# Rework of the kernel tail: output projection of the two head groups, tail PSUM bank assignment, and the order of the first U evacuation

A Trainium2 kernel in raw Bass, reviewed for correctness before it was run.

## The reference

~~~python
import numpy as np
import jax
import jax.numpy as jnp
def _softmax(x, axis=-1):
    return jax.nn.softmax(x, axis=axis)
def _gelu(x):
    return jax.nn.gelu(x, approximate=True)
def _silu(x):
    return jax.nn.silu(x)
def _sigmoid(x):
    return jax.nn.sigmoid(x)
def _layernorm(x, axis=-1, eps=1e-05):
    m = jnp.mean(x, axis=axis, keepdims=True)
    v = jnp.var(x, axis=axis, keepdims=True)
    return (x - m) / jnp.sqrt(v + eps)
def _scatter_add(tgt, idx, src, axis=0):
    return tgt.at[idx].add(src)
def _segment_sum(src, seg, n):
    return jax.ops.segment_sum(src, seg, n)
kernel_name = 'mk_adj_preln_d1_adj_r2_3db841'
def setup_inputs(seed: int=0):
    np.random.seed(seed)
    _w = jnp.asarray
    def _rec_inputs():
        import jax
        import jax.numpy as jnp
        _gk = jax.random.key(seed)
        x = -0.001547 + 1.001 * jax.random.normal(jax.random.fold_in(_gk, 1), (512, 128), jnp.float32)
        _a = jax.random.bernoulli(jax.random.fold_in(_gk, 2), 0.00390625, (512, 512))
        _a = jnp.logical_or(_a, jnp.swapaxes(_a, -1, -2))
        _a = jnp.logical_or(_a, jnp.eye(512, dtype=bool))
        adj = _a.astype(jnp.int32)
        return (x, adj)
    x, adj = _rec_inputs()
    def _L0_gnn_setup():
        import jax, jax.numpy as jnp
        import numpy as np
        BT, BN, D, H = (512, 512, 128, 8)
        DH = D // H
        key = jax.random.key(seed)
        ks = jax.random.split(key, 16)
        s = 1.0 / np.sqrt(D)
        return {'h_target': jax.random.normal(ks[0], (BT, D), jnp.float32), 'h_neigh': jax.random.normal(ks[1], (BN, D), jnp.float32), 'adjacency': jax.random.randint(ks[2], (BT, BN), 0, 2, jnp.int32), 'edge_types': jax.random.randint(ks[3], (BT, BN), 0, 2, jnp.int32), 'Wq': jax.random.normal(ks[4], (D, D), jnp.float32) * s, 'bq': jnp.zeros((D,), jnp.float32), 'Wk': jax.random.normal(ks[5], (D, D), jnp.float32) * s, 'bk': jnp.zeros((D,), jnp.float32), 'Wv': jax.random.normal(ks[6], (D, D), jnp.float32) * s, 'bv': jnp.zeros((D,), jnp.float32), 'Wo': jax.random.normal(ks[7], (D, D), jnp.float32) * s, 'bo': jnp.zeros((D,), jnp.float32), 'E': jax.random.normal(ks[8], (2, D), jnp.float32)}
    _L0_gnn_all = _L0_gnn_setup()
    _L0_gnn_in = {k: v for k, v in _L0_gnn_all.items() if k in ('h_neigh', 'Wq', 'bq', 'Wk', 'bk', 'Wv', 'bv', 'Wo', 'bo', 'E')}
    del _L0_gnn_all
    return {'x': x, 'adj': adj, 'L0_gnn_h_neigh': _L0_gnn_in['h_neigh'], 'L0_gnn_Wq': _L0_gnn_in['Wq'], 'L0_gnn_bq': _L0_gnn_in['bq'], 'L0_gnn_Wk': _L0_gnn_in['Wk'], 'L0_gnn_bk': _L0_gnn_in['bk'], 'L0_gnn_Wv': _L0_gnn_in['Wv'], 'L0_gnn_bv': _L0_gnn_in['bv'], 'L0_gnn_Wo': _L0_gnn_in['Wo'], 'L0_gnn_bo': _L0_gnn_in['bo'], 'L0_gnn_E': _L0_gnn_in['E']}
def reference(x, adj, L0_gnn_h_neigh, L0_gnn_Wq, L0_gnn_bq, L0_gnn_Wk, L0_gnn_bk, L0_gnn_Wv, L0_gnn_bv, L0_gnn_Wo, L0_gnn_bo, L0_gnn_E):
    import jax
    import jax.numpy as jnp
    def _L0_gnn_ref(h_target, h_neigh, adjacency, edge_types, Wq, bq, Wk, bk, Wv, bv, Wo, bo, E):
        import jax, jax.numpy as jnp
        import numpy as np
        BT, BN, D, H = (512, 512, 128, 8)
        DH = D // H
        Bt, d = h_target.shape
        Bn = h_neigh.shape[0]
        msg = h_neigh[None, :, :] + E[edge_types]
        q = (h_target @ Wq.T + bq).reshape(Bt, H, DH)
        k = (msg @ Wk.T + bk).reshape(Bt, Bn, H, DH)
        v = (msg @ Wv.T + bv).reshape(Bt, Bn, H, DH)
        scores = jnp.einsum('bhd,bnhd->bhn', q, k) / np.sqrt(DH).astype(np.float32)
        mask = adjacency[:, None, :] == 0
        scores = jnp.where(mask, jnp.float32(-1000000000.0), scores)
        attn = jax.nn.softmax(scores, axis=-1)
        attn = jnp.where(mask, jnp.float32(0.0), attn)
        out = jnp.einsum('bhn,bnhd->bhd', attn, v).reshape(Bt, d)
        return out @ Wo.T + bo
    h = jnp.maximum(_layernorm(x, axis=-1), 0.0)
    x = x + _L0_gnn_ref(h, L0_gnn_h_neigh, adj, adj, L0_gnn_Wq, L0_gnn_bq, L0_gnn_Wk, L0_gnn_bk, L0_gnn_Wv, L0_gnn_bv, L0_gnn_Wo, L0_gnn_bo, L0_gnn_E)
    return x
_drawn_inputs = setup_inputs
def setup_inputs(seed=0):
    import zlib
    import numpy as np
    out = dict(_drawn_inputs(seed))
    spreads = {'L0_gnn_bq': (0.0, 0.368),
     'L0_gnn_bk': (0.0, 0.8),
     'L0_gnn_bv': (0.0, 0.1),
     'L0_gnn_bo': (0.0, 0.1)}
    factors = {}
    for name, (base, spread) in spreads.items():
        noise = np.random.default_rng([zlib.crc32(name.encode()), seed]).standard_normal(out[name].shape)
        drawn = base * np.exp(spread * noise) if base else spread * noise
        out[name] = jnp.asarray(drawn.astype(out[name].dtype))
    for name, factor in factors.items():
        out[name] = (out[name] * factor).astype(out[name].dtype)
    return out
~~~

## The kernel before

This version passed the check below.

~~~python
from contextlib import ExitStack
import concourse.bass as bass
from concourse import mybir
B, N, D, H = 512, 512, 128, 8
DH = D // H
P = 128
BT, NT = B // P, N // P
PARTS = 3
Q_SLOTS = (0, 1, 2, 0, 1, 0)
K_SLOTS = (2, 1, 0, 1, 0, 0)
Q_PLACES = (0, 1, 2)
K_PLACES = (2, 1, 0)
SLOT_RUNS = ((0, 3), (3, 2), (5, 1))
PICKED = 2
PAIR_ROWS = DH * len(Q_SLOTS)
MAX_ROWS = 2
STACK = PAIR_ROWS + MAX_ROWS
G = 2
HG = H // G
CT = P // HG
MASKED = -(2.0**30)
FLOOR = -(2.0**29)
TINY = 1e-30
EPS = 1e-5
A_BANKS = (0, 1, 7)
A_AHEAD = 8
B_BANKS = (2, 3, 4)
ACC_BANK, MAX_BANK, MISC_BANK = 5, 6, 7
PV_AT = H * NT - A_AHEAD
K_BANKS, Q_BANKS, HT_BANK, WARM_BANK, V_BANK = (0, 1), (2, 5), 3, 6, 7
PICK_BANKS = {"k": (4, 6), "q": (1, 3)}
POOL_TILE = 2
PIECES = ((0, 3), (3, BT - 3))
HALVES = 2
HB = B // HALVES
TAIL_ACC, TAIL_SUMS, TAIL_SPREAD, TAIL_OUT = (5, 0), (1, 6), (7, 2), (3, 4)
WARM_UP = 9
KEEP_WARM = 1
DVE_MASKED = H * NT - A_AHEAD
def gnn_kernel(nc, x_in, adj_b, adj_n, pack_k, pack_w, bias_rows, out):
    f32, bf16, i32 = mybir.dt.float32, mybir.dt.bfloat16, mybir.dt.int32
    ACT = mybir.ActivationFunctionType
    ALU = mybir.AluOpType
    ctx = ExitStack()
    with ctx:
        def sb(name, shape, dt=f32):
            return ctx.enter_context(nc.sbuf_tensor(name, shape, dt))
        def sem(name):
            return ctx.enter_context(nc.semaphore(name))
        part_dram = {
            "q": nc.dram_tensor("q_parts_dram", (PARTS, D, B), bf16, kind="Internal").ap(),
            "k": nc.dram_tensor("k_parts_dram", (PARTS, D, N), bf16, kind="Internal").ap(),
        }
        xt = sb("xt", [P, BT, D])
        xn = sb("xn", [P, BT, D])
        stats = sb("stats", [P, BT, 6])
        mean_var = sb("mean_var", [P, BT, 2])
        std = sb("std", [P, BT])
        rstd = sb("rstd", [P, BT])
        eps = sb("eps", [P, 1])
        warm = sb("warm", [P, 1])
        warm2 = sb("warm2", [P, 1])
        hT = sb("hT", [P, B])
        pk = sb("pk", [P, N + D + 4])
        hnT, wkT = pk[:, 0:N], pk[:, N:N + D]
        bq_col, bk_col, e1_col = (pk[:, N + D + i:N + D + i + 1] for i in range(3))
        pw = sb("pw", [P, 4 * D])
        wqT, wvT = pw[:, 0:D], pw[:, D:2 * D]
        brow = sb("brow", [P, 2 * D])
        bv_row, bo_row = brow[:, 0:D], brow[:, D:2 * D]
        msgT = sb("msgT", [P, N])
        parts = {"q": sb("q_parts", [P, PARTS, B], bf16), "k": sb("k_parts", [P, PARTS, N], bf16)}
        QS = sb("QS", [P, H, B], bf16)
        KS = sb("KS", [P, H, N], bf16)
        adj_b_sb = sb("adj_b_sb", [P, BT * N], i32)
        adj_n_sb = sb("adj_n_sb", [P, NT * B], i32)
        mask_b = sb("mask_b", [P, BT, N], bf16)
        mask_n = sb("mask_n", [P, NT, B], bf16)
        V = sb("V", [P, NT, H, CT])
        masked_scores = sb("masked_scores", [P, len(A_BANKS), N], bf16)
        masked_n = sb("masked_n", [P, H * NT - DVE_MASKED, B])
        row_max = sb("row_max", [P, H, BT])
        max_parts = sb("max_parts", [P, H, BT, MAX_ROWS], bf16)
        prob = sb("prob", [P, H, NT, B])
        ident = sb("ident", [P, P])
        ident16 = sb("ident16", [P, P], bf16)
        minus16 = sb("minus16", [P, P], bf16)
        warm_up = sb("warm_up", [P, 512], bf16)
        pick = {"q": sb("q_pick", [P, PARTS, PICKED, PAIR_ROWS], bf16),
                "k": sb("k_pick", [P, PARTS, PICKED, PAIR_ROWS], bf16)}
        pick_sum = sb("pick_sum", [P, HG])
        U = sb("U", [P, G, B])
        recip = sb("recip", [P, G, BT * HG])
        tiny = sb("tiny", [P, 1])
        ctxT = sb("ctxT", [P, G, B])
        resid = sb("resid", [P, BT, D])
        partial = sb("partial", [P, BT, D])
        y = sb("y", [P, BT, D])
        ps = ctx.enter_context(nc.psum_tensor("ps", [P, 8, 512], f32))
        x_loaded, pk_loaded, pw_loaded, rows_loaded = (
            sem("x_loaded"), sem("pk_loaded"), sem("pw_loaded"), sem("rows_loaded"))
        adj_b_loaded, adj_n_loaded = sem("adj_b_loaded"), sem("adj_n_loaded")
        part_written = {"q": sem("q_part_written"), "k": sem("k_part_written")}
        stacked = {"q": sem("q_stacked"), "k": sem("k_stacked")}
        stored = [sem(f"stored{i}") for i in range(HALVES)]
        eps_set, idents_zero, idents_ready, pick_ready, ones_ready = (
            sem("eps_set"), sem("idents_zero"), sem("idents_ready"), sem("pick_ready"), sem("ones_ready"))
        msg_ready, stats_ready, mean_ready, std_ready, rstd_ready, xn_ready = (
            sem("msg_ready"), sem("stats_ready"), sem("mean_ready"), sem("std_ready"), sem("rstd_ready"),
            sem("xn_ready"))
        xT_ready, hT_ready = sem("xT_ready"), sem("hT_ready")
        projected = {"q": sem("q_projected"), "k": sem("k_projected")}
        part_ready = {"q": sem("q_part_ready"), "k": sem("k_part_ready")}
        part_taken = {"q": sem("q_part_taken"), "k": sem("k_part_taken")}
        half_ready = {"q": sem("q_half_ready"), "k": sem("k_half_ready")}
        half_taken = {"q": sem("q_half_taken"), "k": sem("k_half_taken")}
        picked = {"q": sem("q_picked"), "k": sem("k_picked")}
        pick_placed = {"q": sem("q_pick_placed"), "k": sem("k_pick_placed")}
        warm_set, picks_zero, picks_set = sem("warm_set"), sem("picks_zero"), sem("picks_set")
        v_projected, v_ready = sem("v_projected"), sem("v_ready")
        mask_b_ready, mask_n_ready, mask_b_pool_ready, mask_n_pool_ready = (
            sem("mask_b_ready"), sem("mask_n_ready"), sem("mask_b_pool_ready"), sem("mask_n_pool_ready"))
        masked_ready = sem("masked_ready")
        scores_b, max_found, high_ready, max_split, max_turned, max_placed = (
            sem("scores_b"), sem("max_found"), sem("high_ready"), sem("max_split"), sem("max_turned"),
            sem("max_placed"))
        scores_n, exp_done, pv_done, u_ready = sem("scores_n"), sem("exp_done"), sem("pv_done"), sem("u_ready")
        sums_turned, tiny_ready, recip_ready, recip_spread, ctx_ready = (
            sem("sums_turned"), sem("tiny_ready"), sem("recip_ready"), sem("recip_spread"), sem("ctx_ready"))
        out_projected, resid_ready, partial_ready, y_ready = (
            sem("out_projected"), sem("resid_ready"), sem("partial_ready"), sem("y_ready"))
        block = ctx.enter_context(nc.Block())
        @block.sync
        def _(sp):
            sp.dma_start(xt[:, :, :], x_in).then_inc(x_loaded, 16)
            sp.dma_start(pw[:, :], pack_w).then_inc(pw_loaded, 16)
            for name in ("k", "q"):
                sp.wait_ge(part_ready[name], PARTS)
                sp.wait_ge(half_ready[name], PARTS)
                sp.dma_start(part_dram[name].rearrange("s f b -> f s b"), parts[name][:, :, :]).then_inc(
                    part_written[name], 16)
            for name, stack, slots, places in (("k", KS, K_SLOTS, K_PLACES), ("q", QS, Q_SLOTS, Q_PLACES)):
                sp.wait_ge(part_written[name], 16)
                rows = part_dram[name].rearrange("s (d h) b -> (s d) h b", h=H)
                for slot, length in SLOT_RUNS:
                    place = places[slots[slot]]
                    sp.dma_start(stack[DH * slot:DH * (slot + length), PICKED:H, :],
                                 rows[DH * place:DH * (place + length), PICKED:H, :]).then_inc(stacked[name], 16)
            sp.wait_ge(y_ready, 1)
            sp.dma_start(out[:, 0:PIECES[0][1] * D], y[:, 0:PIECES[0][1], :]).then_inc(stored[0], 16)
            sp.wait_ge(stored[0], 16)
        @block.gpsimd
        def _(pool):
            nc.gpsimd.memset(eps[:, :], EPS).then_inc(eps_set, 1)
            nc.gpsimd.memset(ident[:, :], 0.0)
            nc.gpsimd.memset(ident16[:, :], 0.0)
            nc.gpsimd.memset(minus16[:, :], 0.0)
            nc.gpsimd.memset(pick_sum[:, :], 0.0).then_inc(idents_zero, 1)
            pool.wait_ge(idents_zero, 1)
            for m, value in ((ident16, 1.0), (ident, 1.0), (minus16, -1.0)):
                nc.gpsimd.affine_select(out=m[:, :], in_=m[:, :], compare_op=ALU.not_equal, fill=value, base=0,
                                        pattern=[[-1, P]], channel_multiplier=1).then_inc(idents_ready, 1)
            nc.gpsimd.affine_select(out=pick_sum[:, :], in_=pick_sum[:, :], compare_op=ALU.not_equal, fill=1.0,
                                    base=-DH, pattern=[[-CT, HG]], channel_multiplier=1).then_inc(pick_ready, 1)
            nc.gpsimd.memset(V[:, :, :, :], 1.0).then_inc(ones_ready, 1)
            nc.gpsimd.memset(tiny[:, :], TINY).then_inc(tiny_ready, 1)
            pool.wait_ge(tiny_ready, 1)
            for j in range(HG):
                nc.gpsimd.memset(tiny[j * CT:j * CT + DH, :], 0.0).then_inc(tiny_ready, 1)
            pool.wait_ge(ones_ready, 1)
            nc.gpsimd.memset(KS[PAIR_ROWS:STACK, :, :], 1.0).then_inc(ones_ready, 1)
            pool.wait_ge(ones_ready, 2)
            pool.wait_ge(x_loaded, 16)
            pool.wait_ge(rows_loaded, 16)
            nc.gpsimd.tensor_tensor(resid[:, :, :], xt[:, :, :],
                                    bo_row.rearrange("p (t c) -> p t c", t=1).to_broadcast([P, BT, D]),
                                    ALU.add).then_inc(resid_ready, 1)
            pool.wait_ge(adj_b_loaded, 16)
            pool.wait_ge(resid_ready, 1)
            for t in range(POOL_TILE, BT):
                nc.gpsimd.tensor_scalar(mask_b[:, t, :], adj_b_sb[:, t * N:(t + 1) * N], 0.0, MASKED,
                                        ALU.is_equal, ALU.mult).then_inc(mask_b_pool_ready, 1)
            pool.wait_ge(adj_n_loaded, 16)
            for t in range(POOL_TILE, NT):
                nc.gpsimd.tensor_scalar(mask_n[:, t, :], adj_n_sb[:, t * B:(t + 1) * B], 0.0, MASKED,
                                        ALU.is_equal, ALU.mult).then_inc(mask_n_pool_ready, 1)
            for h in range(H):
                pool.wait_ge(max_found, (h + 1) * BT)
                nc.gpsimd.tensor_copy(max_parts[:, h, :, 0], row_max[:, h, :]).then_inc(high_ready, 1)
                pool.wait_ge(high_ready, h + 1)
                nc.gpsimd.tensor_tensor(max_parts[:, h, :, 1], row_max[:, h, :], max_parts[:, h, :, 0],
                                        ALU.subtract).then_inc(max_split, 1)
        @block.scalar
        def _(act):
            act.dma_start(pk[:, :], pack_k).then_inc(pk_loaded, 16)
            act.dma_start(brow[:, :], bias_rows.to_broadcast([P, 2 * D])).then_inc(rows_loaded, 16)
            act.dma_start(adj_b_sb[:, :], adj_b).then_inc(adj_b_loaded, 16)
            act.dma_start(adj_n_sb[:, :], adj_n).then_inc(adj_n_loaded, 16)
            act.wait_ge(eps_set, 1)
            nc.scalar.activation(warm[:, :], eps[:, :], ACT.Sqrt)
            def take_part(name, bank, bias, place, n):
                if n == 0:
                    act.wait_ge(projected[name], 1)
                else:
                    act.wait_ge(part_taken[name], n)
                nc.scalar.activation(parts[name][:, place, 0:HB], ps[:, bank, 0:HB], ACT.Identity,
                                     bias=bias).then_inc(part_ready[name], 1)
            def place_stack(name, stack, h):
                act.wait_ge(picked[name], h + 1)
                nc.scalar.activation(stack[0:PAIR_ROWS, h, :], ps[0:PAIR_ROWS, PICK_BANKS[name][h], :],
                                     ACT.Copy).then_inc(pick_placed[name], 1)
            act.wait_ge(mean_ready, 1)
            nc.scalar.activation(std[:, :], mean_var[:, :, 1], ACT.Sqrt, bias=eps[:, :]).then_inc(std_ready, 1)
            for n in range(PARTS):
                take_part("k", K_BANKS[0], bk_col, K_PLACES[n], n)
            for n in range(PARTS):
                take_part("q", Q_BANKS[0], bq_col, Q_PLACES[n], n)
                if n == 0:
                    place_stack("k", KS, 0)
            place_stack("q", QS, 0)
            place_stack("q", QS, 1)
            nc.scalar.activation(warm2[:, :], eps[:, :], ACT.Exp)
            def place_max(h):
                act.wait_ge(max_turned, h + 1)
                nc.scalar.activation(QS[PAIR_ROWS:STACK, h, :], ps[PAIR_ROWS:STACK, MAX_BANK, :],
                                     ACT.Copy).then_inc(max_placed, 1)
            place_max(0)
            for h in range(H):
                for t in range(NT):
                    k = h * NT + t
                    if k < DVE_MASKED:
                        act.wait_ge(scores_n, k + 1)
                        scores = ps[:, B_BANKS[k % len(B_BANKS)], :]
                    else:
                        act.wait_ge(masked_ready, k + 1 - DVE_MASKED)
                        scores = masked_n[:, k - DVE_MASKED, :]
                    nc.scalar.activation(prob[:, h, t, :], scores, ACT.Exp, scale=DH ** -0.5).then_inc(exp_done, 1)
                    if t == 1 and h + 1 < H:
                        place_max(h + 1)
                    if k == PV_AT + NT - 1:
                        act.wait_ge(pv_done, 1)
                        act.wait_ge(tiny_ready, 1 + HG)
                        nc.scalar.activation(U[:, 0, :], ps[:, ACC_BANK, :], ACT.Identity,
                                             bias=tiny[:, :]).then_inc(u_ready, 1)
            for i, (first, tiles) in enumerate(PIECES):
                act.wait_ge(pv_done, 2 + i)
                nc.scalar.activation(U[:, 1, first * P:(first + tiles) * P], ps[:, TAIL_ACC[i], 0:tiles * P],
                                     ACT.Identity, bias=tiny[:, :]).then_inc(u_ready, 1)
            act.wait_ge(y_ready, 2)
            act.dma_start(out[:, PIECES[1][0] * D:BT * D], y[:, PIECES[1][0]:BT, :]).then_inc(stored[1], 16)
            act.wait_ge(stored[1], 16)
        @block.vector
        def _(dve):
            nc.vector.memset(warm_up[:, :], 1.0).then_inc(warm_set, 1)
            nc.vector.memset(pick["q"][:, :, :, :], 0.0).then_inc(picks_zero, 1)
            nc.vector.memset(pick["k"][:, :, :, :], 0.0).then_inc(picks_zero, 1)
            dve.wait_ge(picks_zero, 2)
            dve.wait_ge(idents_ready, 1)
            by_head = ident16[:, :].rearrange("p (d h) -> p h d", h=H)
            for name, slots in (("q", Q_SLOTS), ("k", K_SLOTS)):
                for slot in range(len(slots)):
                    last = nc.vector.tensor_copy(
                        pick[name][:, slots[slot], :, DH * slot:DH * (slot + 1)], by_head[:, 0:PICKED, :])
            last.then_inc(picks_set, 1)
            dve.wait_ge(x_loaded, 16)
            for t in range(BT):
                last = nc.vector.bn_stats(stats[:, t, :], xt[:, t, :])
            last.then_inc(stats_ready, 1)
            dve.wait_ge(stats_ready, 1)
            for t in range(BT):
                last = nc.vector.bn_aggr(mean_var[:, t, :], stats[:, t, :])
            last.then_inc(mean_ready, 1)
            dve.wait_ge(pk_loaded, 16)
            nc.vector.tensor_scalar(msgT[:, :], hnT, e1_col, None, ALU.add).then_inc(msg_ready, 1)
            dve.wait_ge(std_ready, 1)
            nc.vector.reciprocal(rstd[:, :], std[:, :]).then_inc(rstd_ready, 1)
            dve.wait_ge(mean_ready, 1)
            dve.wait_ge(rstd_ready, 1)
            for t in range(BT):
                nc.vector.tensor_scalar(xn[:, t, :], xt[:, t, :], mean_var[:, t, 0:1], rstd[:, t:t + 1],
                                        ALU.subtract, ALU.mult).then_inc(xn_ready, 1)
            def take_part(name, bank, bias, place, n):
                if n == 0:
                    dve.wait_ge(projected[name], 2)
                else:
                    dve.wait_ge(half_taken[name], n)
                nc.vector.tensor_scalar(parts[name][:, place, HB:B], ps[:, bank, 0:HB], bias, None,
                                        ALU.add).then_inc(half_ready[name], 1)
            def place_v(t):
                nc.vector.tensor_tensor(
                    V[:, t, :, 0:DH], ps[:, V_BANK, t * D:(t + 1) * D].rearrange("p (h d) -> p h d", h=H),
                    bv_row.rearrange("p (h d) -> p h d", h=H), ALU.add).then_inc(v_ready, 1)
            take_part("k", K_BANKS[1], bk_col, K_PLACES[0], 0)
            dve.wait_ge(xT_ready, 1)
            nc.vector.tensor_scalar(hT[:, :], ps[:, HT_BANK, :], 0.0, None, ALU.max).then_inc(hT_ready, 1)
            take_part("k", K_BANKS[1], bk_col, K_PLACES[1], 1)
            dve.wait_ge(adj_b_loaded, 16)
            nc.vector.tensor_scalar(mask_b[:, 0:POOL_TILE, :],
                                    adj_b_sb[:, 0:POOL_TILE * N].rearrange("p (t n) -> p t n", n=N), 0.0, MASKED,
                                    ALU.is_equal, ALU.mult).then_inc(mask_b_ready, 1)
            take_part("k", K_BANKS[1], bk_col, K_PLACES[2], 2)
            dve.wait_ge(v_projected, 2)
            dve.wait_ge(ones_ready, 1)
            dve.wait_ge(rows_loaded, 16)
            for n in range(PARTS):
                take_part("q", Q_BANKS[1], bq_col, Q_PLACES[n], n)
                place_v(n)
            place_v(NT - 1)
            dve.wait_ge(picked["k"], PICKED)
            nc.vector.tensor_copy(KS[0:PAIR_ROWS, 1, :], ps[0:PAIR_ROWS, PICK_BANKS["k"][1], :]).then_inc(
                pick_placed["k"], 1)
            dve.wait_ge(adj_n_loaded, 16)
            nc.vector.tensor_scalar(mask_n[:, 0:POOL_TILE, :],
                                    adj_n_sb[:, 0:POOL_TILE * B].rearrange("p (t b) -> p t b", b=B), 0.0,
                                    MASKED, ALU.is_equal, ALU.mult).then_inc(mask_n_ready, 1)
            dve.wait_ge(mask_b_ready, 1)
            for h in range(H):
                for t in range(BT):
                    k = h * BT + t
                    if h == 0 and t >= POOL_TILE:
                        dve.wait_ge(mask_b_pool_ready, t + 1 - POOL_TILE)
                    dve.wait_ge(scores_b, k + 1)
                    nc.vector.tensor_tensor_reduce(
                        out=masked_scores[:, k % len(A_BANKS), :], in0=ps[:, A_BANKS[k % len(A_BANKS)], :], in1=mask_b[:, t, :],
                        scale=1.0, scalar=FLOOR, op0=ALU.add, op1=ALU.max,
                        accum_out=row_max[:, h, t:t + 1]).then_inc(max_found, 1)
            def invert_sums(step, bank, g, first, tiles):
                at = slice(first * HG, (first + tiles) * HG)
                dve.wait_ge(sums_turned, step + 1)
                nc.vector.reciprocal(recip[:, g, at], ps[:, bank, at]).then_inc(recip_ready, 1)
            def normalise(step, bank, g, first, tiles):
                at = slice(first * P, (first + tiles) * P)
                dve.wait_ge(recip_spread, step + 1)
                nc.vector.tensor_tensor(ctxT[:, g, at], ps[:, bank, at], U[:, g, at], ALU.mult).then_inc(ctx_ready, 1)
            def mask_scores(k):
                dve.wait_ge(scores_n, k + 1)
                nc.vector.tensor_tensor(masked_n[:, k - DVE_MASKED, :], ps[:, B_BANKS[k % len(B_BANKS)], :],
                                        mask_n[:, k % NT, :], ALU.add).then_inc(masked_ready, 1)
            for k in range(DVE_MASKED, H * NT - 1):
                mask_scores(k)
            invert_sums(0, MISC_BANK, 0, 0, BT)
            mask_scores(H * NT - 1)
            normalise(0, MISC_BANK, 0, 0, BT)
            invert_sums(1, TAIL_SUMS[0], 1, *PIECES[0])
            dve.wait_ge(out_projected, 1)
            dve.wait_ge(resid_ready, 1)
            nc.vector.tensor_tensor(partial[:, :, :], ps[:, MISC_BANK, :].rearrange("p (t c) -> p t c", t=BT),
                                    resid[:, :, :], ALU.add).then_inc(partial_ready, 1)
            def finish(i):
                tiles = slice(PIECES[i][0], sum(PIECES[i]))
                dve.wait_ge(out_projected, 2 + i)
                nc.vector.tensor_tensor(y[:, tiles, :],
                                        ps[:, TAIL_OUT[i], :].rearrange("p (t c) -> p t c", t=BT)[:, tiles, :],
                                        partial[:, tiles, :], ALU.add).then_inc(y_ready, 1)
            normalise(1, TAIL_SPREAD[0], 1, *PIECES[0])
            invert_sums(2, TAIL_SUMS[1], 1, *PIECES[1])
            dve.wait_ge(partial_ready, 1)
            finish(0)
            normalise(2, TAIL_SPREAD[1], 1, *PIECES[1])
            finish(1)
        @block.tensor
        def _(pe):
            pe.wait_ge(warm_set, 1)
            for _ in range(WARM_UP):
                nc.tensor.matmul(ps[:, WARM_BANK, :], warm_up[:, 0:P], warm_up[:, :], start=True, stop=True)
            pe.wait_ge(idents_ready, 3)
            def take_away(name, banks, place, n):
                for i, ready, taken in ((0, part_ready, part_taken), (1, half_ready, half_taken)):
                    pe.wait_ge(ready[name], n + 1)
                    nc.tensor.matmul(ps[:, banks[i], 0:HB], minus16[:, :],
                                     parts[name][:, place, i * HB:(i + 1) * HB], start=False, stop=n == PARTS - 2,
                                     skip_group_check=True).then_inc(taken[name], 1)
            def project(name, banks, weights, operand):
                for i in range(HALVES):
                    nc.tensor.matmul(ps[:, banks[i], 0:HB], weights, operand[:, i * HB:(i + 1) * HB], start=True,
                                     stop=False, skip_group_check=True).then_inc(projected[name], 1)
            def pick_heads(name, places, h, n):
                last = nc.tensor.matmul(ps[0:PAIR_ROWS, PICK_BANKS[name][h], :], pick[name][:, n, h, :],
                                        parts[name][:, places[n], :], start=n == 0, stop=n == PARTS - 1)
                if n == PARTS - 1:
                    last.then_inc(picked[name], 1)
            pe.wait_ge(msg_ready, 1)
            project("k", K_BANKS, wkT, msgT)
            for t in range(BT):
                pe.wait_ge(xn_ready, t + 1)
                last = nc.tensor.transpose(ps[:, HT_BANK, t * P:(t + 1) * P], xn[:, t, :], ident[:, :])
            last.then_inc(xT_ready, 1)
            pe.wait_ge(pw_loaded, 16)
            def project_v(tiles):
                for t in tiles:
                    last = nc.tensor.matmul(ps[:, V_BANK, t * D:(t + 1) * D], msgT[:, t * P:(t + 1) * P], wvT,
                                            start=True, stop=True)
                last.then_inc(v_projected, 1)
            project_v((0, 1))
            take_away("k", K_BANKS, K_PLACES[0], 0)
            project_v((2, 3))
            pe.wait_ge(hT_ready, 1)
            project("q", Q_BANKS, wqT, hT)
            take_away("k", K_BANKS, K_PLACES[1], 1)
            pe.wait_ge(picks_set, 1)
            pe.wait_ge(part_ready["k"], PARTS)
            pe.wait_ge(half_ready["k"], PARTS)
            for n in range(PARTS):
                pick_heads("k", K_PLACES, 0, n)
            take_away("q", Q_BANKS, Q_PLACES[0], 0)
            for n in range(PARTS):
                pick_heads("k", K_PLACES, 1, n)
            take_away("q", Q_BANKS, Q_PLACES[1], 1)
            pe.wait_ge(part_ready["q"], PARTS)
            pe.wait_ge(half_ready["q"], PARTS)
            for h in range(PICKED):
                for n in range(PARTS):
                    pick_heads("q", Q_PLACES, h, n)
            def score_by_target(h, t):
                k = h * BT + t
                if A_BANKS[k % len(A_BANKS)] == V_BANK:
                    pe.wait_ge(v_ready, NT)
                if k >= len(A_BANKS):
                    pe.wait_ge(max_found, k + 1 - len(A_BANKS))
                nc.tensor.matmul(ps[:, A_BANKS[k % len(A_BANKS)], :], QS[0:PAIR_ROWS, h, t * P:(t + 1) * P],
                                 KS[0:PAIR_ROWS, h, :], start=True, stop=True).then_inc(scores_b, 1)
            def turn_max(h):
                pe.wait_ge(max_split, h + 1)
                if h >= 1:
                    pe.wait_ge(max_placed, h)
                for t in range(BT):
                    last = nc.tensor.matmul(ps[PAIR_ROWS:STACK, MAX_BANK, t * P:(t + 1) * P], max_parts[:, h, t, :],
                                            minus16[:, :], start=True, stop=True)
                last.then_inc(max_turned, 1)
            def score_by_neighbour(h, t):
                k = h * NT + t
                bank = ps[:, B_BANKS[k % len(B_BANKS)], :]
                before = k - len(B_BANKS)
                if before >= DVE_MASKED:
                    pe.wait_ge(masked_ready, before + 1 - DVE_MASKED)
                elif before >= 0:
                    pe.wait_ge(exp_done, before + 1)
                if k < DVE_MASKED:
                    if k == 0:
                        pe.wait_ge(mask_n_ready, 1)
                    if POOL_TILE <= k < NT:
                        pe.wait_ge(mask_n_pool_ready, k + 1 - POOL_TILE)
                    nc.tensor.matmul(bank, ident16[:, :], mask_n[:, t, :], start=True, stop=False)
                if t == 0:
                    pe.wait_ge(max_placed, h + 1)
                nc.tensor.matmul(bank, KS[0:STACK, h, t * P:(t + 1) * P], QS[0:STACK, h, :], start=k >= DVE_MASKED,
                                 stop=True).then_inc(scores_n, 1)
            def first_product_with_v(t):
                pe.wait_ge(exp_done, (HG - 1) * NT + t + 1)
                for j in range(HG):
                    last = nc.tensor.matmul(ps[j * CT:(j + 1) * CT, ACC_BANK, :], V[:, t, j, :], prob[:, j, t, :],
                                            start=t == 0, stop=t == NT - 1, tile_position=(0, j * CT))
                if t == NT - 1:
                    last.then_inc(pv_done, 1)
            def last_product_with_v(i, t):
                pe.wait_ge(exp_done, (H - 1) * NT + t + 1)
                first, tiles = PIECES[i]
                for j in range(HG):
                    last = nc.tensor.matmul(ps[j * CT:(j + 1) * CT, TAIL_ACC[i], 0:tiles * P], V[:, t, HG + j, :],
                                            prob[:, HG + j, t, first * P:(first + tiles) * P], start=t == 0,
                                            stop=t == NT - 1, tile_position=(0, j * CT))
                if t == NT - 1:
                    last.then_inc(pv_done, 1)
            def turn_sums(step, bank, g, first, tiles):
                pe.wait_ge(u_ready, step + 1)
                for t in range(first, first + tiles):
                    last = nc.tensor.matmul(ps[:, bank, t * HG:(t + 1) * HG], U[:, g, t * P:(t + 1) * P],
                                            pick_sum[:, :], start=True, stop=True)
                last.then_inc(sums_turned, 1)
            def spread_recip(step, bank, g, first, tiles):
                pe.wait_ge(recip_ready, step + 1)
                for t in range(first, first + tiles):
                    for j in range(HG):
                        last = nc.tensor.matmul(
                            ps[j * CT:(j + 1) * CT, bank, t * P:(t + 1) * P],
                            recip[:, g, t * HG + j:t * HG + j + 1].to_broadcast([P, CT]), ident[:, :],
                            start=True, stop=True, tile_position=(0, j * CT))
                last.then_inc(recip_spread, 1)
            def project_out(step, bank, g, first, tiles):
                pe.wait_ge(ctx_ready, step + 1)
                for t in range(first, first + tiles):
                    last = nc.tensor.matmul(ps[:, bank, t * D:(t + 1) * D], ctxT[:, g, t * P:(t + 1) * P],
                                            pw[:, (2 + g) * D:(3 + g) * D], start=True, stop=True)
                last.then_inc(out_projected, 1)
            pe.wait_ge(pick_placed["k"], 1)
            pe.wait_ge(pick_placed["q"], 1)
            for k in range(A_AHEAD):
                if k == BT:
                    pe.wait_ge(pick_placed["k"], PICKED)
                    pe.wait_ge(pick_placed["q"], PICKED)
                score_by_target(k // BT, k % BT)
                if k == BT + 2:
                    turn_max(0)
                for _ in range(KEEP_WARM):
                    nc.tensor.matmul(ps[:, ACC_BANK, :], ident16[:, :], warm_up[:, :], start=True, stop=True)
            pe.wait_ge(ones_ready, 2)
            pe.wait_ge(pick_ready, 1)
            pe.wait_ge(v_ready, NT)
            for k in range((H - 1) * NT):
                if k + A_AHEAD == PICKED * BT:
                    pe.wait_ge(stacked["k"], 16 * len(SLOT_RUNS))
                    pe.wait_ge(stacked["q"], 16 * len(SLOT_RUNS))
                if k + A_AHEAD < H * BT:
                    score_by_target((k + A_AHEAD) // BT, (k + A_AHEAD) % BT)
                score_by_neighbour(k // NT, k % NT)
                if k % NT == NT - 2 and k // NT + 1 < H:
                    turn_max(k // NT + 1)
                if k >= PV_AT:
                    first_product_with_v(k - PV_AT)
            pe.wait_ge(max_found, H * BT)
            score_by_neighbour(H - 1, 0)
            score_by_neighbour(H - 1, 1)
            score_by_neighbour(H - 1, 2)
            turn_sums(0, MISC_BANK, 0, 0, BT)
            last_product_with_v(0, 0)
            score_by_neighbour(H - 1, 3)
            spread_recip(0, MISC_BANK, 0, 0, BT)
            last_product_with_v(0, 1)
            last_product_with_v(0, 2)
            last_product_with_v(0, 3)
            project_out(0, MISC_BANK, 0, 0, BT)
            last_product_with_v(1, 0)
            pe.wait_ge(max_placed, H)
            pe.wait_ge(exp_done, H * NT)
            turn_sums(1, TAIL_SUMS[0], 1, *PIECES[0])
            last_product_with_v(1, 1)
            last_product_with_v(1, 2)
            last_product_with_v(1, 3)
            pe.wait_ge(partial_ready, 1)
            spread_recip(1, TAIL_SPREAD[0], 1, *PIECES[0])
            turn_sums(2, TAIL_SUMS[1], 1, *PIECES[1])
            project_out(1, TAIL_OUT[0], 1, *PIECES[0])
            spread_recip(2, TAIL_SPREAD[1], 1, *PIECES[1])
            project_out(2, TAIL_OUT[1], 1, *PIECES[1])
def kernel(x, adj, L0_gnn_h_neigh, L0_gnn_Wq, L0_gnn_bq, L0_gnn_Wk, L0_gnn_bk, L0_gnn_Wv, L0_gnn_bv, L0_gnn_Wo,
           L0_gnn_bo, L0_gnn_E):
    import numpy as np
    import concourse.bacc as bacc
    from concourse.bass_utils import run_bass_kernel_spmd
    x, adj, hn = np.asarray(x), np.asarray(adj), np.asarray(L0_gnn_h_neigh)
    Wq, Wk, Wv, Wo = (np.asarray(w) for w in (L0_gnn_Wq, L0_gnn_Wk, L0_gnn_Wv, L0_gnn_Wo))
    bq, bk, bv, bo = (np.asarray(b) for b in (L0_gnn_bq, L0_gnn_bk, L0_gnn_bv, L0_gnn_bo))
    E = np.asarray(L0_gnn_E)
    def by_dim(w):
        return w.reshape(H, DH, -1).transpose(1, 0, 2).reshape(D, -1)
    wo = np.zeros((G, HG, CT, D), Wo.dtype)
    wo[:, :, :DH] = Wo.T.reshape(G, HG, DH, D)
    cols = [by_dim(bq), by_dim(bk), E[1][:, None], np.zeros((D, 1), E.dtype)]
    arrays = {
        "x_dram": x.reshape(P, BT * D),
        "adj_b_dram": adj.reshape(P, BT * N),
        "adj_n_dram": adj.reshape(P, BT, NT, P).transpose(3, 2, 1, 0).reshape(P, NT * B),
        "pack_k_dram": np.concatenate([hn.T, by_dim(Wk).T, *cols], axis=1),
        "pack_w_dram": np.concatenate([by_dim(Wq).T, Wv.T, *wo.reshape(G, P, D)], axis=1),
        "bias_rows_dram": np.concatenate([bv, bo])[None],
    }
    arrays = {n: np.ascontiguousarray(a) for n, a in arrays.items()}
    nc = bacc.Bacc("TRN2", target_bir_lowering=False, num_devices=1)
    args = [nc.dram_tensor(n, a.shape, mybir.dt.from_np(a.dtype), kind="ExternalInput").ap() for n, a in arrays.items()]
    out = nc.dram_tensor("out_dram", (P, BT * D), mybir.dt.float32, kind="ExternalOutput").ap()
    gnn_kernel(nc, *args, out)
    r = run_bass_kernel_spmd(nc, [arrays], core_ids=[0])
    return r.results[0]["out_dram"].reshape(B, D)
~~~

## The change

The tail should do less VectorE work. Instead of evacuating the first head group's output projection into `partial` and adding the second group's afterwards, both groups now accumulate in PSUM in the `TAIL_OUT` banks, and `finish` adds only `resid`. Bank 7 is free earlier, so it takes the first tail sums and bank 1 takes the first tail spread. ScalarE evacuates `U[:, 0]` one exp earlier, so the first group's normalisation can start sooner.

~~~diff
--- before.py
+++ after.py
@@ -32,9 +32,9 @@
 POOL_TILE = 2
 PIECES = ((0, 3), (3, BT - 3))
 HALVES = 2
 HB = B // HALVES
-TAIL_ACC, TAIL_SUMS, TAIL_SPREAD, TAIL_OUT = (5, 0), (1, 6), (7, 2), (3, 4)
+TAIL_ACC, TAIL_SUMS, TAIL_SPREAD, TAIL_OUT = (5, 0), (7, 6), (1, 2), (3, 4)
 WARM_UP = 9
 KEEP_WARM = 1
 DVE_MASKED = H * NT - A_AHEAD
 def gnn_kernel(nc, x_in, adj_b, adj_n, pack_k, pack_w, bias_rows, out):
@@ -93,9 +93,8 @@
         recip = sb("recip", [P, G, BT * HG])
         tiny = sb("tiny", [P, 1])
         ctxT = sb("ctxT", [P, G, B])
         resid = sb("resid", [P, BT, D])
-        partial = sb("partial", [P, BT, D])
         y = sb("y", [P, BT, D])
         ps = ctx.enter_context(nc.psum_tensor("ps", [P, 8, 512], f32))
         x_loaded, pk_loaded, pw_loaded, rows_loaded = (
             sem("x_loaded"), sem("pk_loaded"), sem("pw_loaded"), sem("rows_loaded"))
@@ -126,10 +125,9 @@
             sem("max_placed"))
         scores_n, exp_done, pv_done, u_ready = sem("scores_n"), sem("exp_done"), sem("pv_done"), sem("u_ready")
         sums_turned, tiny_ready, recip_ready, recip_spread, ctx_ready = (
             sem("sums_turned"), sem("tiny_ready"), sem("recip_ready"), sem("recip_spread"), sem("ctx_ready"))
-        out_projected, resid_ready, partial_ready, y_ready = (
-            sem("out_projected"), sem("resid_ready"), sem("partial_ready"), sem("y_ready"))
+        out_projected, resid_ready, y_ready = sem("out_projected"), sem("resid_ready"), sem("y_ready")
         block = ctx.enter_context(nc.Block())
         @block.sync
         def _(sp):
             sp.dma_start(xt[:, :, :], x_in).then_inc(x_loaded, 16)
@@ -227,8 +225,13 @@
             place_max(0)
             for h in range(H):
                 for t in range(NT):
                     k = h * NT + t
+                    if k == PV_AT + NT - 1:
+                        act.wait_ge(pv_done, 1)
+                        act.wait_ge(tiny_ready, 1 + HG)
+                        nc.scalar.activation(U[:, 0, :], ps[:, ACC_BANK, :], ACT.Identity,
+                                             bias=tiny[:, :]).then_inc(u_ready, 1)
                     if k < DVE_MASKED:
                         act.wait_ge(scores_n, k + 1)
                         scores = ps[:, B_BANKS[k % len(B_BANKS)], :]
                     else:
@@ -236,13 +239,8 @@
                         scores = masked_n[:, k - DVE_MASKED, :]
                     nc.scalar.activation(prob[:, h, t, :], scores, ACT.Exp, scale=DH ** -0.5).then_inc(exp_done, 1)
                     if t == 1 and h + 1 < H:
                         place_max(h + 1)
-                    if k == PV_AT + NT - 1:
-                        act.wait_ge(pv_done, 1)
-                        act.wait_ge(tiny_ready, 1 + HG)
-                        nc.scalar.activation(U[:, 0, :], ps[:, ACC_BANK, :], ACT.Identity,
-                                             bias=tiny[:, :]).then_inc(u_ready, 1)
             for i, (first, tiles) in enumerate(PIECES):
                 act.wait_ge(pv_done, 2 + i)
                 nc.scalar.activation(U[:, 1, first * P:(first + tiles) * P], ps[:, TAIL_ACC[i], 0:tiles * P],
                                      ACT.Identity, bias=tiny[:, :]).then_inc(u_ready, 1)
@@ -341,21 +339,17 @@
             invert_sums(0, MISC_BANK, 0, 0, BT)
             mask_scores(H * NT - 1)
             normalise(0, MISC_BANK, 0, 0, BT)
             invert_sums(1, TAIL_SUMS[0], 1, *PIECES[0])
-            dve.wait_ge(out_projected, 1)
-            dve.wait_ge(resid_ready, 1)
-            nc.vector.tensor_tensor(partial[:, :, :], ps[:, MISC_BANK, :].rearrange("p (t c) -> p t c", t=BT),
-                                    resid[:, :, :], ALU.add).then_inc(partial_ready, 1)
             def finish(i):
                 tiles = slice(PIECES[i][0], sum(PIECES[i]))
-                dve.wait_ge(out_projected, 2 + i)
+                dve.wait_ge(resid_ready, 1)
+                dve.wait_ge(out_projected, 1 + i)
                 nc.vector.tensor_tensor(y[:, tiles, :],
                                         ps[:, TAIL_OUT[i], :].rearrange("p (t c) -> p t c", t=BT)[:, tiles, :],
-                                        partial[:, tiles, :], ALU.add).then_inc(y_ready, 1)
+                                        resid[:, tiles, :], ALU.add).then_inc(y_ready, 1)
             normalise(1, TAIL_SPREAD[0], 1, *PIECES[0])
             invert_sums(2, TAIL_SUMS[1], 1, *PIECES[1])
-            dve.wait_ge(partial_ready, 1)
             finish(0)
             normalise(2, TAIL_SPREAD[1], 1, *PIECES[1])
             finish(1)
         @block.tensor
@@ -475,14 +469,17 @@
                             ps[j * CT:(j + 1) * CT, bank, t * P:(t + 1) * P],
                             recip[:, g, t * HG + j:t * HG + j + 1].to_broadcast([P, CT]), ident[:, :],
                             start=True, stop=True, tile_position=(0, j * CT))
                 last.then_inc(recip_spread, 1)
-            def project_out(step, bank, g, first, tiles):
-                pe.wait_ge(ctx_ready, step + 1)
+            def project_out(i, g):
+                pe.wait_ge(ctx_ready, 1 if g == 0 else 2 + i)
+                first, tiles = PIECES[i]
                 for t in range(first, first + tiles):
-                    last = nc.tensor.matmul(ps[:, bank, t * D:(t + 1) * D], ctxT[:, g, t * P:(t + 1) * P],
-                                            pw[:, (2 + g) * D:(3 + g) * D], start=True, stop=True)
-                last.then_inc(out_projected, 1)
+                    last = nc.tensor.matmul(ps[:, TAIL_OUT[i], t * D:(t + 1) * D], ctxT[:, g, t * P:(t + 1) * P],
+                                            pw[:, (2 + g) * D:(3 + g) * D], start=g == 0, stop=g == G - 1,
+                                            skip_group_check=True)
+                if g == G - 1:
+                    last.then_inc(out_projected, 1)
             pe.wait_ge(pick_placed["k"], 1)
             pe.wait_ge(pick_placed["q"], 1)
             for k in range(A_AHEAD):
                 if k == BT:
@@ -517,22 +514,22 @@
             spread_recip(0, MISC_BANK, 0, 0, BT)
             last_product_with_v(0, 1)
             last_product_with_v(0, 2)
             last_product_with_v(0, 3)
-            project_out(0, MISC_BANK, 0, 0, BT)
-            last_product_with_v(1, 0)
             pe.wait_ge(max_placed, H)
             pe.wait_ge(exp_done, H * NT)
+            project_out(0, 0)
+            project_out(1, 0)
+            last_product_with_v(1, 0)
             turn_sums(1, TAIL_SUMS[0], 1, *PIECES[0])
             last_product_with_v(1, 1)
             last_product_with_v(1, 2)
             last_product_with_v(1, 3)
-            pe.wait_ge(partial_ready, 1)
             spread_recip(1, TAIL_SPREAD[0], 1, *PIECES[0])
             turn_sums(2, TAIL_SUMS[1], 1, *PIECES[1])
-            project_out(1, TAIL_OUT[0], 1, *PIECES[0])
+            project_out(0, 1)
             spread_recip(2, TAIL_SPREAD[1], 1, *PIECES[1])
-            project_out(2, TAIL_OUT[1], 1, *PIECES[1])
+            project_out(1, 1)
 def kernel(x, adj, L0_gnn_h_neigh, L0_gnn_Wq, L0_gnn_bq, L0_gnn_Wk, L0_gnn_bk, L0_gnn_Wv, L0_gnn_bv, L0_gnn_Wo,
            L0_gnn_bo, L0_gnn_E):
     import numpy as np
     import concourse.bacc as bacc
~~~

## The check

The check is the build for the chip, then a run in the instruction-level simulator with its race detector on. The run must end, and the outputs must be finite and agree with the reference within bounds. The ways it can end:

A. it passes
B. a data race: two accesses to the same memory (SBUF, PSUM or DRAM) that nothing orders, a PSUM bank conflict among them
C. a semaphore race: a wait that different increments can meet, or an increment or clear that is not ordered with a wait and can change what the wait sees
D. deadlock or hang: instructions wait on each other for ever, whether the build finds the cycle, the simulator stops, or the run times out
E. NaN or inf turns up in an output or on the way
F. wrong values: finite, but they differ from the reference by more than the check allows
G. a read of memory that was never written or still holds another tile's data, or an access out of bounds
H. the build refuses the kernel: no space, an operand or instruction that the hardware rules do not allow, or a check of the builder such as low-precision accumulation
I. the chip stops the program with an error

## The review, before the run

**Least trusted place: `project_out` accumulating across g.** Each piece now runs in two passes. `project_out(i, 0)` uses `start=g == 0`. `project_out(i, 1)` comes many matmuls later with `start=False`.

`PIECES = ((0, 3), (3, 1))` and `TAIL_OUT = (3, 4)`, so bank 3 holds tiles 0, 1 and 2 in columns 0:128, 128:256 and 256:384. All three cover all 128 partitions. The g=0 pass therefore issues three `start=True` matmuls into one bank and leaves all three groups open.

The Trainium skill's PSUM page says a starting matmul clears the written-bits of the whole 2 KiB bank over the quadrants it writes, not only those of its own columns. Traced for bank 3:
- Start of t=0: the bits of columns 0:128 are set.
- Start of t=1: the whole bank is cleared, then 128:256 is set.
- Start of t=2: the whole bank is cleared, then 256:384 is set.
- g=1, t=0 and t=1: the bits are clear, so the product overwrites and heads 0–3 are lost.
- g=1, t=2: the bits are set, so it accumulates correctly.

Bank 4 holds only tile 3, one group, and is right.

`finish(0)` then writes `resid + ctx_1 @ Wo_1` for tiles 0 and 1. With `x.reshape(P, BT * D)` those are rows 4p and 4p+1, which is 256 of 512 rows. The missing term is half of the output projection. Each row has only a few neighbours, so the term is of order 0.5, far beyond any bound. The values stay finite.

`skip_group_check=True` silences the group check, so nothing stops this earlier. The other uses of that flag, `project`/`take_away`, keep one open group per bank. `first_product_with_v` opens four groups in one bank, but in four different quadrants (CT = 32). The old `project_out` closed every group (`start=True, stop=True`), so cleared bits did no harm.

**U evacuation moved before exp 27.** ACT waits `pv_done` 1. This comes from `first_product_with_v(3)` at PE k=27, which needs `exp_done` 16 and, before it, `masked_ready` 1. Neither needs exp 27. `place_max(7)` runs after exp 25 and needs `turn_max(7)` at PE k=26, which is earlier. There is no cycle. Bank 5 is written again by `last_product_with_v(0, 0)` only after `turn_sums(0)` waited for `u_ready` 1.

**Bank 3 and 4 reuse.** The last scores in bank 3 are k=31, in bank 4 k=29. DVE reads both in `mask_scores`. `pe.wait_ge(exp_done, H * NT)` now precedes `project_out(0, 0)`, and exp 31 waited for `masked_ready` 8. Ordered.

**Bank 7.** `turn_sums(1, 7)` follows PE's wait on `ctx_ready` 1, which `normalise(0)` increments after reading bank 7. Ordered.

**Bank 1.** Its last score readers are covered by `pe.wait_ge(max_found, H * BT)`. **Bank 0** likewise. **Bank 6** is covered by `max_placed` 8. **Bank 2** (k=30) is covered by `exp_done` 32.

**Counts.**
- `ctx_ready`: 1, 2, 3 from `normalise`. Waits are 1 for both g=0 passes, then 2 and 3.
- `out_projected`: two increments, both at g=1. Waits are 1 and 2.
- `recip_ready`, `sums_turned`, `recip_spread`, `u_ready`: three increments each, waits 1 to 3.
- `pv_done`: 1, 2, 3. `y_ready`: 1 and 2.
- No wait on `partial_ready` is left.

**Tail order.** DVE runs normalise(1), invert_sums(2), finish(0), normalise(2), finish(1). PE runs spread(1), turn_sums(2), project_out(0,1), spread(2), project_out(1,1). Each wait of one of the two on the other is met by an earlier instruction of that other engine. No deadlock.

**Other.** `resid` is read after `resid_ready` 1. `finish` takes one PSUM and one SBUF input. All the columns it reads have been written. Shapes and slices agree.

Chances: A 8%, B 2%, C 1%, D 1%, E 1%, F 84%, G 1%, H 2%, I 0%.

Forecast: F

## The result

The version gave wrong values.

~~~text
output 0 (512, 128): relative error 3.424e-01 (under 2e-2 is asked for); farthest at (173, 69): -0.495221346616745 for 2.809844493865967
~~~

## The repair

A later version passed the same check. Against the failing version:

~~~diff
--- before.py
+++ after.py
@@ -475,7 +475,7 @@
                 first, tiles = PIECES[i]
                 for t in range(first, first + tiles):
                     last = nc.tensor.matmul(ps[:, TAIL_OUT[i], t * D:(t + 1) * D], ctxT[:, g, t * P:(t + 1) * P],
-                                            pw[:, (2 + g) * D:(3 + g) * D], start=g == 0, stop=g == G - 1,
+                                            pw[:, (2 + g) * D:(3 + g) * D], start=g == 0 and t == first, stop=g == G - 1,
                                             skip_group_check=True)
                 if g == G - 1:
                     last.then_inc(out_projected, 1)
~~~

## Why

The fault is in the rewritten `project_out`. It issues its matmuls with `start=g == 0, stop=g == G - 1`, and it is called once per piece for g=0 and again, much later, for g=1. The sum of the two head groups is therefore meant to form in PSUM.

`PIECES` is `((0, 3), (3, BT - 3))` with BT = 4, and `TAIL_OUT` is (3, 4). Bank 3 takes tiles 0, 1 and 2 in columns 0:128, 128:256 and 256:384, on all 128 partitions. Bank 4 takes tile 3 alone.

The PSUM page of the Trainium skill says that a starting matmul clears the written-bits, not the data, over the whole 2 KiB bank in every quadrant it writes. In `project_out(0, 0)` every one of the three matmuls starts:

- t=0 clears the bank, writes columns 0:128 and sets their bits.
- t=1 clears the bank again, so the bits of 0:128 go. It sets 128:256.
- t=2 clears it once more, so the bits of 128:256 go. It sets 256:384.

All three g=0 products are still in the bank, but only tile 2 has its bits set. In `project_out(0, 1)` no matmul starts. Tiles 0 and 1 find clear bits and overwrite, so the product of heads 0 to 3 is lost. Tile 2 adds as intended. `finish(0)` then adds `resid` to all three tiles. Tile 3 in bank 4 is the only open group of its bank and by the same rule comes out right.

The message fits this. The kernel maps x by `x.reshape(P, BT * D)`, so output row r is tile r mod 4. The farthest element, (173, 69), is row 4·43 + 1, which is tile 1, one of the two damaged tiles. The values are finite, because every column that is read was written.

The old version closed each group with `start=True, stop=True` and added the two groups on VectorE through `partial`. Cleared bits did no harm there, since nothing accumulated later.

The repair is one condition: `start=g == 0 and t == first`. Of the `project_out` matmuls, only t=0 of the g=0 pass now clears bank 3. For g=0, tiles 1 and 2 find clear bits, overwrite what the old scores left there, and set their bits. For g=1 all three tiles find set bits and add. In bank 4, t == first is tile 3, so its behaviour does not change. This cures the arithmetic rather than silencing the check, and the later version passed.

The repair leaves the rest of the change alone: the new `TAIL_SUMS` and `TAIL_SPREAD` banks, the earlier evacuation of `U[:, 0, :]`, the removal of `partial` and `partial_ready`, and the new wait counts. Since the version with all of them passes, none of them causes the error by itself.

The evidence does not give the error row by row, so it does not show directly that tiles 2 and 3 were right. It also does not define the relative error, so 3.424e-01 cannot be recomputed. What the group check would have said without `skip_group_check=True` is not run.

## On a chip

It would do harm on a chip: tiles 0 and 1 would lose the contribution of heads 0 to 3, and no error would be raised. This rests on the PSUM page of the Trainium skill, which reports as measured on trn2 that a second starting matmul in the same bank and quadrants makes an earlier open group's next matmul overwrite its partial sum. This kernel was not run on a chip here.

## The review in hindsight

The review was right in both the cause and the letter. The deciding step was to put real numbers into `PIECES` and `TAIL_OUT`, find three column ranges in bank 3, and follow the written-bits start by start: "Start of t=2: the whole bank is cleared, then 256:384 is set." From that it predicted overwriting in tiles 0 and 1, correct sums in tiles 2 and 3, and finite values. The reported element, row 173, lies in tile 1, one of the two it named.

It also separated this place from similar ones in the same file. `project` and `take_away` keep one open group per bank, and `first_product_with_v` keeps its four groups in four quadrants. The remark that `skip_group_check=True` silences the group check is supported by the flag's name, but no run shows the check with the flag off.

## What to carry to other kernels

When separately closed PSUM products are turned into an accumulation that stays open across passes, list every column range that shares a bank and quadrant, and follow the written-bits through each start. While one of these sums is open and still to be added to, no matmul in that bank and quadrant may start. Where one start is meant to serve them all, check that it is the first matmul issued there, that it covers every quadrant the others write, and that the ranges are disjoint in columns, since disjoint partitions within one quadrant are not enough; the others then find clear bits, overwrite on their first write and add afterwards. A start that does no harm with `start=True, stop=True` per tile can lose data once a later matmul is meant to add.
